# Cross-attention to cached context followed by group-routed mixture of experts

A Trainium2 kernel in raw Bass, and a series of changes to it. Each change is traced through the code, then its result is given.

The kernel runs 16 batches with four head groups each, 64 groups in all, and then eight chunks of mixture-of-experts work. In each group Tensor forms scores step by step over 13 key tiles in `st`, Activation takes exponentials, and Vector and Pool share the subtraction that leaves the low part of each split value, after which Tensor weighs the values into `op`. Between steps Tensor fills the two banks of `side` with numbered side jobs, which prepare the next groups' queries and maxima, project finished outputs and route tokens. Vector drains these jobs in the same order. Each queue runs in order, and semaphores such as `s_fill`, `s_drain`, `s_ex`, `s_lo` and `s_lo_pool` carry every dependence between queues.

## The inputs

The reference program's inputs, by name, type and shape:

~~~text
x: float32 [16, 256, 128]
ctx_768: float32 [16, 1601, 96]
L0_xattn_Wq: float32 [128, 1024]
L0_xattn_Wk: float32 [96, 1024]
L0_xattn_Wv: float32 [96, 1024]
L0_xattn_Wo: float32 [1024, 128]
L0_xattn_bo: float32 [128]
L0_ffn_router_weight: float32 [32, 128]
L0_ffn_router_bias: float32 [32]
L0_ffn_gate_w: float32 [32, 64, 128]
L0_ffn_up_w: float32 [32, 64, 128]
L0_ffn_down_w: float32 [32, 128, 64]
L0_ffn_shared_gate_w: float32 [128, 128]
L0_ffn_shared_up_w: float32 [128, 128]
L0_ffn_shared_down_w: float32 [128, 128]
~~~

## The kernel

This version passes the check below. Parts that the changes do not touch are left out, as marked.

~~~python
from contextlib import ExitStack
import concourse.bass as bass
from concourse import mybir
ALU = mybir.AluOpType
ACT = mybir.ActivationFunctionType
AX = mybir.AxisListType
F32 = mybir.dt.float32
F32R = mybir.dt.float32r
P = 128
BANK = 512
TOP_K, N_EGROUP, TOPK_EGROUP, ROUTE_SCALE = 4, 4, 2, 2.5
EPS = 1e-5
BIG = 1e30
def xattn_moe(nc, x, ctx_keys, ctx_turned, last_keys, attn_w, bo, router_wT, router_b, moe_w, w_rows, r_rows, out):
    T, D = x.shape[1], x.shape[2]
    B, DC, KEYS = ctx_turned.shape
    NC = KEYS - 1
    NQ = T * P // B
    DH, H = 64, 16
    E = router_wT.shape[1]
    NP = moe_w.shape[1]
    SCALE = float(DH) ** -0.5
    assert D == P and NQ == 2 * P and E == 32 and NP == E // 2 + 1
    GH = 4
    GQ = GH * NQ
    NGB = H // GH
    NG = B * NGB
    FULL = NC // P
    TAIL = NC - FULL * P
    S = FULL + 1
    MAXW = NC // 4
    NT = GQ // P
    NM = 4 * NT
    NCH = T // 4
    OW = DC + 1
    assert TAIL == P // 2 and NC % 4 == 0
    stack = ExitStack()
    with stack:
        def sb(where, name, shape, dt=F32):
            return where.enter_context(nc.sbuf_tensor(name, shape, dt))
        def sem(name):
            return stack.enter_context(nc.semaphore(name))
# ... lines 43 to 50 left out
            B_raw = sb(whole, "B_raw", [P, NGB, 3, P])
        B_lo = sb(stack, "B_lo", [P, NGB, 3, P], F32R)
        oT = sb(stack, "oT", [OW, GQ])
        r_rep = sb(stack, "r_rep", [DC, GQ])
        o_hi = sb(stack, "o_hi", [P, 3, NQ], F32R)
        with ExitStack() as whole:
            o_all = sb(whole, "o_all", [P, 3, NQ])
        o_lo = sb(stack, "o_lo", [P, 3, NQ], F32R)
        y_sum = sb(stack, "y_sum", [P, NQ])
        den = sb(stack, "den", [GQ // 16, 2, 16])
        inverse = sb(stack, "inverse", [GQ // 16, 16])
        rwT = sb(stack, "rwT", [P, E])
        rb_rows = sb(stack, "rb_rows", [P, E])
        earlier = sb(stack, "earlier", [P, N_EGROUP, N_EGROUP])
        power = sb(stack, "power", [P, 4])
        stats = sb(stack, "stats", [P, 4, 6])
        moments = sb(stack, "moments", [P, 4, 2])
        var_eps = sb(stack, "var_eps", [P, 4])
        rstd = sb(stack, "rstd", [P, 4])
        xn = sb(stack, "xn", [P, 4, D])
        x2f = sb(stack, "x2f", [P, 2 * P])
        e_row = sb(stack, "e_row", [NT, 2, P])
        last_T = sb(stack, "last_T", [OW, B])
        B_sum = sb(stack, "B_sum", [OW, D])
        B_rest = sb(stack, "B_rest", [DC, D])
        spare = sb(stack, "spare", [P, 1])
# ... lines 77 to 130 left out
        st = stack.enter_context(nc.psum_tensor("st", [P, 2, 2, BANK], F32))
        op = stack.enter_context(nc.psum_tensor("op", [P, 2, BANK], F32))
        side = stack.enter_context(nc.psum_tensor("side", [P, 2, BANK], F32))
# ... lines 134 to 186 left out
        s_oe = sem("output_kept")
        s_rc = sem("denominators_inverted")
        s_wh = sem("moe_weights_hi_kept")
        s_wl = sem("moe_weights_lo_kept")
# ... lines 191 to 198 left out
        s_hd = sem("hidden_made")
        s_hh = sem("hidden_hi_kept")
        s_hl = sem("hidden_lo_kept")
        s_dn = sem("hidden_projected")
        s_yk = sem("turned_output_kept")
        s_yt = sem("output_turned_back")
        s_fin = sem("chunk_finished")
        s_out = sem("chunk_stored")
        both = lambda t: t.rearrange("p a b -> p (a b)")
        PLACES = {2: ("MM", "MM"), 3: ("MM", "M"), 4: ("MM", "MM"), 5: ("MM", "M"), 6: ("MM", "M"),
                  7: ("MM", "MM"), 8: ("MM", "MM"), 9: ("MM", "MM"), 10: ("MM", "M"), 11: ("", "T"),
                  12: ("", "", "ZQQ")}
        EXTRA = {1: {3: "V", 5: "U"}, 2: {5: "L", 3: "N"}, 3: {5: "R"}}
        KINDS = "MULNRZVTQ"
        JOBS0 = 6
        J0_X, J0_Q, J0_Q1, J0_T = 0, 1, 3, 5
        def places(g):
            i = g % NGB
            drop = {0: "Z", 1: "V", NG - 2: "LQ", NG - 1: "MTQ"}.get(g, "")
            at = {t: (ab[0], ab[1] + EXTRA.get(i, {}).get(t, ""), *ab[2:]) for t, ab in PLACES.items()}
            return {t: tuple("".join(o for o in part if o not in drop) for part in ab) for t, ab in at.items()}
        order = ["".join("".join(parts) for parts in places(g).values()) for g in range(NG)]
        first_job = [JOBS0 + sum(len(o) for o in order[:g]) for g in range(NG + 1)]
        JOBS_END = first_job[NG]
        def jobs_at(g):
            return {kind: [first_job[g] + j for j, o in enumerate(order[g]) if o == kind] for kind in KINDS}
        def turns(body):
            for b in range(B):
                for i in range(NGB):
                    body(b, i, b * NGB + i)
        def bank(j):
            return side[:, j % 2, :]
        HALF = 6
        def tile_of(s):
            return s if s < HALF else FULL if s == HALF else s - 1
        def step_of(tile):
            return tile if tile < HALF else tile + 1
        def rows(s):
            return TAIL if s == HALF else P
        DT = DC // 3
        def stacked(tile, n, banks):
            return [(tile[:, n, 0:2, 0:DC], banks[:, :, 0:DC]),
                    (tile[:, n, 2, 0:DC], banks[:, 0, DC:2 * DC]),
                    (tile[:, n, :, DC:P], banks[:, 1, DC:2 * DC].rearrange("p (k m) -> p k m", k=3))]
        def unstacked(tile, where, k):
            last = slice(3 * NQ, GQ)
            if k == 0:
                return [(tile[0:DC, 0:BANK], where[0:DC, :]),
                        (tile[0:DT, last], where[DC:P, 0:NQ]),
                        (tile[DT:2 * DT, last], where[DC:P, NQ:BANK])]
            return [(tile[0:DC, BANK:3 * NQ], where[0:DC, 0:NQ]),
                    (tile[2 * DT:DC, last], where[DC:P, 0:NQ])]
        POOL_STEPS = (3, 5, 7, 9, 12)
        DVE_STEPS = tuple(s for s in range(S) if s not in POOL_STEPS)
        def slot(s):
            return 3 if s == HALF else tile_of(s) % 3
        def wait_rest(eng, g, s):
            if s < 0:
                g, s = g - 1, s + S
            if g >= 0:
                mine, done = (POOL_STEPS, s_lo_pool) if s in POOL_STEPS else (DVE_STEPS, s_lo)
                eng.wait_ge(done, g * len(mine) + mine.index(s) + 1)
        PIECES = (slice(0, 3), slice(3, 6), slice(6, 9), slice(9, 13))
        def hslot(g):
            return g % 4
        block = stack.enter_context(nc.Block())
        @block.sync
        def _(sp):
            sp.dma_start(x1[:, 2:4, :], x[:, 0:2, :]).then_inc(s_x, 16)
            sp.dma_start(aw[:, 0:2, :], attn_w[:, 0:2, :]).then_inc(s_w[0], 16)
            sp.dma_start(keys_tur[:, :], ctx_turned[0]).then_inc(s_tur, 16)
            sp.dma_start(aw[:, 2:4, :], attn_w[:, 2:4, :]).then_inc(s_w[1], 16)
            sp.dma_start(keys_nat[:, :, :], ctx_keys[0]).then_inc(s_nat, 16)
            sp.dma_start(aw[:, 4:8, :], attn_w[:, 4:8, :]).then_inc(s_w[2], 16)
            sp.wait_ge(s_const, 1)
            sp.dma_start(B_sum[DC:OW, :], bo).then_inc(s_bo, 16)
            sp.dma_start(last_T[:, :], last_keys).then_inc(s_bo, 16)
            sp.dma_start(x1[:, 4:T + 2, :], x[:, 2:T, :]).then_inc(s_xr, 16)
            sp.dma_start(rwT[:, :], router_wT).then_inc(s_rl, 16)
            sp.dma_start(rb_rows[:, :], router_b.to_broadcast([P, E])).then_inc(s_rl, 16)
            def load_context(batch, pieces_split):
                sp.wait_ge(s_v, pieces_split)
                sp.dma_start(keys_tur[:, :], ctx_turned[batch]).then_inc(s_tur, 16)
                sp.dma_start(keys_nat[:, :, :], ctx_keys[batch]).then_inc(s_nat, 16)
            def send_max_row(used, slot):
                sp.wait_ge(s_drain, used)
                sp.dma_start(qT_hi[slot][DC:OW, :].bitcast(F32).rearrange("o (a b) -> o a b", b=P),
                             m_row[:, :].bitcast(F32)).then_inc(s_ml, 16)
            def send_denominators(g):
                sp.wait_ge(s_el, g + 1)
                sp.dma_start(den[:, 1, :], e_row[:, g % 2, :].rearrange("a (c d) -> a c d", d=16)).then_inc(s_dl, 16)
                sp.wait_ge(s_oe, g + 1)
                sp.dma_start(den[:, 0, :], oT[DC:OW, :].rearrange("o (a b) -> o a b", b=16)).then_inc(s_dl, 16)
            def spread_inverted(g):
                sp.wait_ge(s_rc, 2 * g + 2)
                sp.dma_start(r_rows[g % 2].rearrange("(a b) -> a b", b=16), inverse[:, :]).then_inc(s_rd, 16)
                sp.wait_ge(s_rd, 16 * (g + 1))
                sp.wait_ge(s_on, g)
                sp.dma_start(r_rep[:, :], r_rows[g % 2:g % 2 + 1, :].to_broadcast([DC, GQ])).then_inc(s_rr, 16)
            load_context(1, NGB)
            send_max_row(J0_T + 1, 0)
            def load_moe_weights(part, lo, hi):
                sp.dma_start(gud_raw[:, lo:hi, :, :], moe_w[:, lo:hi, :, :]).then_inc(s_mw[part], 16)
            def store_routing(batch):
                sp.wait_ge(s_rw, batch + 1)
# ... lines 304 to 334 left out
            def store_output(c):
                sp.wait_ge(s_fin, c + 1)
                sp.dma_start(out[:, c * 4:c * 4 + 4, :], x1[:, c * 4 + 2:c * 4 + 6, :]).then_inc(s_out, 16)
# ... lines 338 to 357 left out
        def _(pool):
            steps = [0]
            def link(ins):
                steps[0] += 1
                ins.then_inc(s_plink, 1)
                pool.wait_ge(s_plink, steps[0])
            def deviations(count, which):
                pool.wait_ge(s_var, count)
                pool.tensor_tensor(rstd[:, which], var_eps[:, which], power[:, which], ALU.pow).then_inc(s_rstd, 1)
# ... lines 367 to 390 left out
            ins.then_inc(s_const, 1)
            pool.wait_ge(s_abk, 1)
            pool.tensor_tensor(A_lo[:, 1, :, :], A_raw[:, 1, :, :], A_hi[:, 1, :, :].bitcast(F32),
                               ALU.subtract).then_inc(s_Ap, 1)
            def shift(cols, tiles):
                n = tiles.stop - tiles.start
                pool.tensor_scalar(keys_tur[:, cols], keys_tur[:, cols], keys_tur[:, NC:KEYS], None, ALU.subtract)
                return pool.tensor_tensor(keys_nat[:, tiles, :], keys_nat[:, tiles, :],
                                          keys_nat[:, S:S + 1, :].to_broadcast([P, n, DC]), ALU.subtract)
# ... lines 400 to 415 left out
            for c in (2, 3):
                pool.wait_ge(s_abk, c)
                pool.tensor_tensor(A_lo[:, c, :, :], A_raw[:, c, :, :], A_hi[:, c, :, :].bitcast(F32),
                                   ALU.subtract).then_inc(s_Ap, 1)
            def piece_shifted(b, i, g):
                if i == 0:
                    pool.wait_ge(s_nat, 16 * (b + 2))
                    pool.wait_ge(s_tur, 16 * (b + 2))
                shift(slice(i * MAXW, (i + 1) * MAXW), PIECES[i]).then_inc(s_ss, 1)
            def piece_hi(b, i, g):
                other, cols = (b + 1) % 2, slice(i * MAXW, (i + 1) * MAXW)
                pool.wait_ge(s_ss, g + 2)
                if i == 0 and g:
                    pool.wait_ge(s_oe, g)
                pool.tensor_copy(cT_hi[other][0:DC, cols], keys_tur[:, cols])
                pool.tensor_copy(v_hi[other][:, PIECES[i], 0:DC], keys_nat[:, PIECES[i], :]).then_inc(s_sh, 1)
            def piece_lo(b, i, g):
                pool.wait_ge(s_sh, g + 2)
                split_lo((b + 1) % 2, slice(i * MAXW, (i + 1) * MAXW), PIECES[i]).then_inc(s_v, 1)
            def x2_rest(c):
                pool.wait_ge(s_xxh, c + 1)
                pool.tensor_tensor(x2_lo[:, c % 2, :], x2T[:, c * BANK:(c + 1) * BANK],
                                   x2_hi[:, c % 2, :].bitcast(F32), ALU.subtract).then_inc(s_xxl, 1)
            def body(b, i, g):
                for s in POOL_STEPS:
                    pool.wait_ge(s_ex, g * S + s + 1)
                    pool.tensor_tensor(p_lo[:, slot(s), :], p_full[:, (g * S + s) % 2, :],
                                       p_hi[:, slot(s), :].bitcast(F32), ALU.subtract).then_inc(s_lo_pool, 1)
                    if s == 12 and i == 1:
                        deviations(b + 2, slice(0, 4))
                    if s == 9 and g == 0:
                        pool.tensor_copy(B_hi[:, :, :, :], B_raw[:, :, :, :]).then_inc(s_Bh, 1)
                    if s == 9 and g == 1:
                        pool.wait_ge(s_bs, 1)
                        pool.wait_ge(s_Bh, 1)
                        pool.tensor_tensor(B_lo[:, :, :, :], B_raw[:, :, :, :], B_hi[:, :, :, :].bitcast(F32),
                                           ALU.subtract).then_inc(s_Bl, 1)
                    if b < B - 1 and s < 9:
                        {3: piece_shifted, 5: piece_hi, 7: piece_lo}[s](b, i, g)
                    elif g == NG - 1 and s == 7:
                        x2_rest(0)
            turns(body)
            for c in range(NCH):
                for q in range(NP):
                    g = c * NP + q
                    pool.wait_ge(s_hh, g + 1)
                    pool.tensor_tensor(h_lo[:, hslot(g), :], hid[:, hslot(g), :], h_hi[:, hslot(g), :].bitcast(F32),
                                       ALU.subtract).then_inc(s_hl, 1)
                    if c == 1 and q == 10:
                        deviations(B + 2, slice(2, 4))
                    if q == 9 and c + 1 < NCH:
                        x2_rest(c + 1)
        @block.tensor
        def _(pe):
            pe.wait_ge(s_id, 1)
            def turn_tokens(where, count, first):
                pe.wait_ge(s_xn, count)
                for t in range(2):
                    mm = pe.transpose(where[:, t * P:(t + 1) * P], xn[:, first + t, :], ident[:, :])
                mm.then_inc(s_fill, 1)
            def route_logits(where):
                for t in range(2):
                    mm = pe.matmul(where[:, t * E:(t + 1) * E], x2f[:, t * P:(t + 1) * P], rwT[:, :],
                                   start=True, stop=True)
                mm.then_inc(s_fill, 1)
            def multiply_weights(c, banks):
                k = c % 2
                for j in range(2):
                    r = slice(j * DH, (j + 1) * DH)
                    pe.matmul(banks[:, j, k * DC:(k + 1) * DC], aw[r, c, 0:P], aw[r, c, P:P + DC],
                              start=True, stop=True)
                for j in range(2):
                    r = slice(j * DH, (j + 1) * DH)
                    mm = pe.matmul(banks[0:DC, j, 2 * DC + k * P:2 * DC + (k + 1) * P],
                                   aw[r, c, P + DC:P + 2 * DC], aw[r, c, P + 2 * DC:448], start=True, stop=True)
                mm.then_inc(s_ab, 1)
            def project_queries(where, g, half, k):
                for block in ((0, 1), (2,))[k]:
                    o = where[:, block % 2 * NQ:(block % 2 + 1) * NQ]
                    pe.matmul(o, A_hi[:, g, block, :], x_hi[:, half, :], start=True, stop=False)
                    pe.matmul(o, A_hi[:, g, block, :], x_lo[:, half, :], start=False, stop=False)
                    mm = pe.matmul(o, A_lo[:, g, block, :], x_hi[:, half, :], start=False, stop=True)
                mm.then_inc(s_fill, 1)
            def max_scores(where, k, slot, par):
                tile, part = k % (NT), k // (NT)
                return pe.matmul(where[:, 0:MAXW], qT_hi[slot][0:DC, tile * P:(tile + 1) * P],
                                 cT_hi[par][0:DC, part * MAXW:(part + 1) * MAXW], start=True, stop=True)
            def turn_maxima(where):
                pe.transpose(where[0:NT, 0:P], m_neg[:, :], ident[:, :]).then_inc(s_fill, 1)
            def taken_off(where, batch):
                pe.matmul(where[:, 0:D], last_T[:, batch:batch + 1].to_broadcast([OW, P]), B_sum[:, :],
                          start=True, stop=True).then_inc(s_fill, 1)
            turn_tokens(bank(J0_X), 1, 0)
            pe.wait_ge(s_w[0], 16)
            multiply_weights(0, op)
            multiply_weights(1, op)
            pe.wait_ge(s_Al, 1)
            pe.wait_ge(s_drain, J0_X + 1)
            for k in range(2):
                project_queries(bank(J0_Q + k), 0, 0, k)
            pe.wait_ge(s_qh, 2)
            pe.wait_ge(s_ch, 1)
            for k in range(0, NM, 2):
                u = k // 2
                where = (st[:, 0], st[:, 1], op)[u % 3]
                if u >= 3:
                    pe.wait_ge(s_mxd, u - 2)
                elif u == 2:
                    pe.wait_ge(s_b0, 1)
                for j in range(2):
                    tile, part = u % (NT), u // (NT) * 2 + j
                    mm = pe.matmul(where[:, j, 0:MAXW], qT_hi[0][0:DC, tile * P:(tile + 1) * P],
                                   cT_hi[0][0:DC, part * MAXW:(part + 1) * MAXW], start=True, stop=True)
                mm.then_inc(s_mx, 1)
                if u in (3, 5, 7, 9):
                    c = (u + 1) // 2
                    if c == 2:
                        pe.wait_ge(s_drain, J0_Q + 2)
                        pe.wait_ge(s_w[1], 16)
                    elif c == 4:
                        pe.wait_ge(s_abk, 1)
                        pe.wait_ge(s_w[2], 16)
                    multiply_weights(c, side)
                if u == 11:
                    pe.wait_ge(s_abk, 2)
                    pe.wait_ge(s_Ap, 1)
                    for k1 in range(2):
                        project_queries(bank(J0_Q1 + k1), 1, 0, k1)
            pe.wait_ge(s_mxd, NM // 2 - 2)
            multiply_weights(6, st[:, 1])
            multiply_weights(7, st[:, 1])
            pe.wait_ge(s_mc, 1)
            pe.wait_ge(s_drain, J0_T - 1)
            turn_maxima(bank(J0_T))
            def scores(n, s, slot, par):
                tile = tile_of(s)
                keys = slice(tile * P, tile * P + P)
                halves = [slice(j * BANK, (j + 1) * BANK) for j in range(2)]
                into = st[:, (n + s) % 2]
                for j in range(2):
                    pe.matmul(into[:, j, :], cT_hi[par][:, keys], qT_hi[slot][:, halves[j]], start=True, stop=False)
# ... lines 557 to 563 left out
            def weigh(s, par):
                tile = tile_of(s)
                halves = [slice(j * BANK, (j + 1) * BANK) for j in range(2)]
                for j in range(2):
                    pe.matmul(op[0:OW, j, :], v_hi[par][:, tile, :], p_hi[:, slot(s), halves[j]],
                              start=(s == 0), stop=False)
                for j in range(2):
# ... lines 571 to 595 left out
            def turn_outputs(where):
                for t in range(2):
                    mm = pe.transpose(where[:, t * P:(t + 1) * P], y_sum[:, t * P:(t + 1) * P], ident[:, :])
                mm.then_inc(s_fill, 1)
            def body(b, i, g):
# ... lines 601 to 603 left out
                made = dict.fromkeys(KINDS, 0)
                def side_jobs(kinds):
                    for kind in kinds:
                        k = made[kind]
                        j = place[kind][k]
                        made[kind] += 1
                        where = bank(j)
                        pe.wait_ge(s_drain, j - 1)
                        if kind == "M":
                            if k == 0:
                                pe.wait_ge(s_qh, 2 * g + 4)
                            if i == NGB - 1 and k in (0, 3 * NT):
                                pe.wait_ge(s_sh, g + (1 if k == 0 else 2))
                            max_scores(where, k, (i + 1) % 2, next_par).then_inc(s_fill, 1)
                        elif kind == "L":
                            turn_tokens(where, b + 2, 0)
                        elif kind == "N":
                            turn_tokens(where, b + 2, 2)
                        elif kind == "R":
                            route_logits(where)
                        elif kind == "U":
                            if b == 0:
                                pe.wait_ge(s_bs, 1)
                                pe.wait_ge(s_bo, 32)
                            taken_off(where, b)
                        elif kind == "Z":
                            project_outputs(where, g - 1)
                        elif kind == "V":
                            pe.wait_ge(s_drain, jobs_at(g - 1)["Z"][0] + 1)
                            turn_outputs(where)
                        elif kind == "T":
                            pe.wait_ge(s_mc, g + 2)
                            turn_maxima(where)
                        else:
                            project_queries(where, (i + 2) % NGB, (g + 2) // NGB % 2, k)
# ... lines 639 to 644 left out
                def pv(s):
                    if s == 0 and g:
                        pe.wait_ge(s_oe, g)
                    wait_rest(pe, g, s)
                    if s == HALF:
                        weigh_half(par)
                    else:
                        weigh(s, par)
                at = places(g)
                for t in range(2, S):
                    qk(t)
                    side_jobs(at[t][0])
                    pv(t - 2)
                    side_jobs(at[t][1])
                pv(S - 2)
                side_jobs(at[S - 1][2])
                if g == NG - 1:
                    pv(S - 1)
                    return
                pe.wait_ge(s_ml, 16 * (g + 2))
                pe.wait_ge(s_ex, n + (S - 1))
                if i == NGB - 1:
                    pe.wait_ge(s_v, NGB * (b + 2))
                scores(n + S, 0, (i + 1) % 2, next_par)
                pe.wait_ge(s_ex, n + S)
                scores(n + S, 1, (i + 1) % 2, next_par)
                pv(S - 1)
            pe.wait_ge(s_v, NGB)
            pe.wait_ge(s_const, 2)
# ... lines 674 to 678 left out
            turns(body)
            gate_ps, up_ps = st[:, 0], st[:, 1]
            def three(o, hi_w, lo_w, hi_x, lo_x, start=True, stop=True):
                pe.matmul(o, hi_w, hi_x, start=start, stop=False)
                pe.matmul(o, hi_w, lo_x, start=False, stop=False)
                return pe.matmul(o, lo_w, hi_x, start=False, stop=stop)
# ... lines 685 to 694 left out
            def turn_output(c):
                pe.wait_ge(s_yk, c + 1)
                for t in range(4):
                    mm = pe.transpose(op[:, 1, t * P:(t + 1) * P], yT[:, t * P:(t + 1) * P], ident[:, :])
                mm.then_inc(s_yt, 1)
            def last_batch_jobs(q):
                where = side[:, 0, :]
                if q == 6:
                    pe.wait_ge(s_drain, JOBS_END)
                    project_outputs(where, NG - 1)
                elif q == 8:
                    pe.wait_ge(s_drain, JOBS_END + 1)
                    turn_outputs(where)
                elif q == 12:
                    pe.wait_ge(s_drain, JOBS_END + 2)
                    turn_tokens(where, B + 2, 2)
                elif q == 15:
                    pe.wait_ge(s_drain, JOBS_END + 3)
                    route_logits(where)
            for c in range(NCH):
# ... lines 715 to 741 left out
        def _(act):
            def tokens_hi(where, half, count):
                act.wait_ge(s_fill, count)
                act.activation(x_hi[:, half, :], where[:, 0:NQ], ACT.Copy).then_inc(s_xh, 1)
            def keep_x2(where, at):
                act.activation(x2T[:, at], where[:, 0:NQ], ACT.Copy).then_inc(s_x2, 1)
            def keep_exponentials(where, filled):
                act.wait_ge(s_fill, filled)
                act.activation(ex[:, :, :], where[:, 0:2 * E].rearrange("p (a b) -> p a b", b=E),
                               ACT.Exp, scale=-1.0).then_inc(s_ls, 1)
            def queries_hi(where, filled, k, slot):
                act.wait_ge(s_fill, filled)
                for into, made in unstacked(qT_hi[slot], where, k):
                    ins = act.activation(into, made, ACT.Copy)
                ins.then_inc(s_qh, 1)
# ... lines 757 to 782 left out
            for n in range(1, 3):
                keep_products(n, side).then_inc(s_abk, 1)
            for k in range(2):
                queries_hi(bank(J0_Q1 + k), J0_Q1 + k + 1, k, 1)
            keep_products(3, st[:, 1]).then_inc(s_abk, 1)
            act.wait_ge(s_Ap, 3)
            def keep_last(group, kept):
                act.wait_ge(s_drain, kept)
                if group >= 2:
                    act.wait_ge(s_rc, 2 * (group - 1))
                act.activation(e_row[:, group % 2, :], m_row[:, :].bitcast(F32), ACT.Exp, scale=SCALE).then_inc(s_el, 1)
            def keep_output(steps):
                act.wait_ge(s_pv, steps)
                act.wait_ge(s_on, steps // S - 1)
                act.activation(oT[:, :], both(op[0:OW]), ACT.Copy).then_inc(s_oe, 1)
            def divided_hi(g, projected):
                act.wait_ge(s_on, g + 1)
                if g:
                    act.wait_ge(s_drain, projected)
                act.activation(o_hi[:, :, :], o_all[:, :, :], ACT.Copy).then_inc(s_oh, 1)
            keep_last(0, J0_T + 1)
            def weights_hi(q):
                act.wait_ge(s_mw[0 if q < 4 else 1 if q < 10 else 2 if q < 16 else 3], 16)
                act.activation(gud_hi[:, q, :, :], gud_raw[:, q, :, :], ACT.Copy).then_inc(s_wh, 1)
            def x2_hi_of(c):
                act.wait_ge(s_x2, B + (c == NCH - 1))
                act.activation(x2_hi[:, c % 2, :], x2T[:, c * BANK:(c + 1) * BANK],
                               ACT.Copy).then_inc(s_xxh, 1)
            def body(b, i, g):
# ... lines 812 to 827 left out
                def low_half():
                    act.wait_ge(s_qk, n + HALF + 1)
                    act.activation(s_half[:, :], both(st[TAIL:P, (n + HALF) % 2]), ACT.Copy).then_inc(s_low, 1)
                exp(0)
                if g:
# ... lines 833 to 865 left out
            def hidden_hi(g):
                act.wait_ge(s_hd, g + 1)
                if g >= 4:
                    act.wait_ge(s_dn, g - 3)
                act.activation(h_hi[:, hslot(g), :], hid[:, hslot(g), :], ACT.Copy).then_inc(s_hh, 1)
            def keep_output_T(c):
                act.wait_ge(s_dn, c * NP + NP)
                act.activation(yT[:, :], op[:, 0, :], ACT.Copy).then_inc(s_yk, 1)
            for c in range(NCH):
                for q in range(NP):
# ... lines 876 to 883 left out
                    else:
                        into = act_g[:, :]
                        if c:
                            act.wait_ge(s_hd, g - NP + 1)
                    act.activation(into, st[:, 0, g % 2, :], ACT.Silu).then_inc(s_si, 1)
                    if g:
                        hidden_hi(g - 1)
# ... lines 891 to 902 left out
        def _(dve):
            steps = [0]
            def link(ins):
                steps[0] += 1
                ins.then_inc(s_link, 1)
                dve.wait_ge(s_link, steps[0])
            def carry():
                dve.memset(spare[:, :], 0.0)
            def first_stats(tiles, first):
                for q, tile in enumerate(tiles):
                    ins = dve.bn_stats(stats[:, first + q, :], x1[:, tile, :])
                link(ins)
            def last_stats(tiles, first):
# ... lines 916 to 919 left out
                which = slice(first, first + len(tiles))
                dve.tensor_scalar(var_eps[:, which], moments[:, which, 1], EPS, None, ALU.add).then_inc(s_var, 1)
            def normalise(tiles, first, count):
                dve.wait_ge(s_rstd, count)
# ... lines 924 to 927 left out
            def tokens_lo(where, half, count):
                dve.wait_ge(s_xh, count)
                dve.tensor_tensor(x_lo[:, half, :], where[:, 0:NQ], x_hi[:, half, :].bitcast(F32),
                                  ALU.subtract).then_inc(s_drain, 1)
            def keep_x2f(where, count):
                dve.wait_ge(s_x2, count)
                dve.tensor_copy(x2f[:, :], where[:, 0:NQ]).then_inc(s_drain, 1)
            def queries_lo(where, count, k, slot):
                dve.wait_ge(s_qh, count)
                high = unstacked(qT_hi[slot], where, k)
                for (into, made), (kept, _) in zip(unstacked(qT_lo[slot], where, k), high):
                    ins = dve.tensor_tensor(into, made, kept.bitcast(F32), ALU.subtract)
                ins.then_inc(s_drain, 1)
            def combine_max():
                dve.tensor_reduce(m_neg[:, :], m_part[:, :, :], AX.X,
                                  ALU.max, negate=True).then_inc(s_mc, 1)
            def keep_max_rows(where, filled):
                dve.wait_ge(s_fill, filled)
                dve.tensor_copy(m_row[:, :], where[0:NT, 0:P]).then_inc(s_drain, 1)
            def invert_denominators(g):
                dve.wait_ge(s_dl, 32 * (g + 1))
                dve.tensor_reduce(inverse[:, :], den[:, :, :].rearrange("p t q -> p q t"), AX.X, ALU.add).then_inc(s_rc, 1)
                dve.wait_ge(s_rc, 2 * g + 1)
                dve.reciprocal(inverse[:, :], inverse[:, :]).then_inc(s_rc, 1)
            def divide_first(g):
                dve.wait_ge(s_rr, 16 * (g + 1))
                dve.tensor_tensor(o_all[0:DC, :, :].rearrange("p k t -> p (k t)"), oT[0:DC, 0:3 * NQ],
                                  r_rep[:, 0:3 * NQ], ALU.mult)
            def divide_last(g):
                for k in range(3):
                    third = slice(k * DT, (k + 1) * DT)
                    ins = dve.tensor_tensor(o_all[DC:P, k, :], oT[third, 3 * NQ:GQ], r_rep[third, 3 * NQ:GQ], ALU.mult)
                ins.then_inc(s_on, 1)
            def divided_lo(g):
                dve.wait_ge(s_oh, g + 1)
                dve.tensor_tensor(o_lo[:, :, :], o_all[:, :, :], o_hi[:, :, :].bitcast(F32),
                                  ALU.subtract).then_inc(s_ol, 1)
            def add_outputs(where, filled, g):
                dve.wait_ge(s_fill, filled)
                if g % NGB:
                    dve.tensor_tensor(y_sum[:, :], where[:, 0:NQ], y_sum[:, :], ALU.add).then_inc(s_drain, 1)
                else:
                    dve.tensor_copy(y_sum[:, :], where[:, 0:NQ]).then_inc(s_drain, 1)
            def add_batch(where, filled, tiles):
                dve.wait_ge(s_fill, filled)
                dve.tensor_tensor(x1[:, tiles, :], where[:, 0:NQ].rearrange("p (t d) -> p t d", t=2),
                                  x1[:, tiles, :], ALU.add).then_inc(s_drain, 1)
            def add_taken_off(where, filled, tiles):
                dve.wait_ge(s_fill, filled)
                plus = where[:, 0:D].rearrange("p (t d) -> p t d", t=1).to_broadcast([P, 2, D])
                dve.tensor_tensor(x1[:, tiles, :], plus, x1[:, tiles, :], ALU.add).then_inc(s_drain, 1)
            one = lambda t: t.rearrange("p t (g a) -> p t g a", a=1)
            square = [P, 2, N_EGROUP, N_EGROUP]
            def exponentials_seen(count):
                dve.wait_ge(s_ls, count)
                dve.memset(spare[:, :], 0.0).then_inc(s_drain, 1)
            def route_sigmoid():
                link(dve.tensor_scalar(ra[:, :, :], ex[:, :, :], 1.0, None, ALU.add))
# ... lines 986 to 1047 left out
            for u in range(NM // 2):
# ... lines 1049 to 1054 left out
                dve.tensor_reduce(m_part[:, tile, part:part + 2], where[:, :, 0:MAXW], AX.X,
                                  ALU.max).then_inc(s_mxd, 1)
            dve.wait_ge(s_mxd, NM // 2)
            combine_max()
            keep_max_rows(bank(J0_T), J0_T + 1)
# ... lines 1060 to 1062 left out
            def weights_lo(q):
                dve.wait_ge(s_wh, q + 1)
                dve.tensor_tensor(gud_lo[:, q, :, :], gud_raw[:, q, :, :],
                                  gud_hi[:, q, :, :].bitcast(F32), ALU.subtract).then_inc(s_wl, 1)
            def body(b, i, g):
# ... lines 1068 to 1070 left out
                def lo(s):
                    if s in DVE_STEPS:
                        m = rows(s)
                        dve.wait_ge(s_ex, n + (s + 1))
                        into_lo = p_hi[TAIL:P, slot(s), :] if s == HALF else p_lo[:, slot(s), :]
                        dve.tensor_tensor(into_lo, p_full[0:m, (n + s) % 2, :],
                                          p_hi[0:m, slot(s), :].bitcast(F32), ALU.subtract).then_inc(s_lo, 1)
                def sum_half():
                    dve.wait_ge(s_low, g + 1)
                    dve.tensor_tensor(s_half[:, :], both(st[0:TAIL, (n + HALF) % 2]), s_half[:, :],
                                      ALU.add).then_inc(s_sum, 1)
                def side_jobs(kinds):
                    for kind in kinds:
                        k = made[kind]
                        j = place[kind][k]
                        made[kind] += 1
                        where, filled = bank(j), j + 1
                        if kind == "M":
                            dve.wait_ge(s_fill, filled)
                            dve.tensor_reduce(m_part[:, k % NT, k // NT:k // NT + 1], where[:, 0:MAXW], AX.X, ALU.max).then_inc(s_drain, 1)
                            if k == NM - 1:
                                dve.wait_ge(s_drain, filled)
                                combine_max()
                        elif kind == "L":
                            tokens_lo(where, (b + 1) % 2, b + 3)
                        elif kind == "N":
                            keep_x2f(where, b + 1)
                        elif kind == "U":
                            add_taken_off(where, filled, slice(2 * b + 2, 2 * b + 4))
                        elif kind == "R":
                            exponentials_seen(b + 1)
                        elif kind == "Z":
                            add_outputs(where, filled, g - 1)
                        elif kind == "V":
                            add_batch(where, filled, slice(2 * b, 2 * b + 2))
                        elif kind == "T":
                            dve.wait_ge(s_ml, 16 * (g + 1))
                            dve.wait_ge(s_el, g + 1)
                            keep_max_rows(where, filled)
                        else:
                            queries_lo(where, 2 * g + 4 + k + 1, k, i % 2)
                def batch_stats():
                    if place["V"]:
                        dve.wait_ge(s_drain, place["V"][0] + 1)
                    first_stats(tiles[2:], 2)
                    last_stats(tiles, 0)
                def early_steps():
# ... lines 1118 to 1123 left out
                    else:
                        route_sigmoid()
                def late_steps(group):
                    if group % NGB == 1:
                        route_groups()
                    elif group % NGB == 2:
                        route_weights(group // NGB - 2)
                    elif group % NGB == 3:
                        route_scores()
                tiles = [2 * b + q for q in (4, 5, 0, 1)]
                at = places(g)
                lo(0)
                for t in range(2, S):
                    if t == S - 1:
                        lo(t - 1)
                        lo(t)
                        if i == 1:
                            batch_stats()
                        elif g:
                            late_steps(g - 1)
                        side_jobs(at[t][0])
                    elif t == HALF:
                        side_jobs(at[t][0])
                        lo(t - 1)
                        sum_half()
                    elif t == S - 2:
                        lo(t - 1)
                        if g:
                            divided_lo(g - 1)
                        side_jobs(at[t][0])
                    elif t == S - 3 and g:
                        side_jobs(at[t][0])
                        divide_first(g - 1)
                        divide_last(g - 1)
                    else:
                        side_jobs(at[t][0])
                        lo(t - 1)
                    side_jobs(at[t][1])
                    if g and t == 4:
                        invert_denominators(g - 1)
                    if g == NG - 1:
                        for q in (2 * t - 4, 2 * t - 3):
                            if q < NP:
                                weights_lo(q)
                side_jobs(at[S - 1][2])
                early_steps()
                if g == NG - 1:
                    late_steps(g)
                if g == 0:
                    link(dve.tensor_reduce(B_sum[0:DC, :], B_raw[0:DC, :, :, :].rearrange("p i k d -> p d (i k)"), AX.X,
                                           ALU.add))
                    for k in range(3):
                        ins = dve.tensor_reduce(B_rest[k * DT:(k + 1) * DT, :],
                                                B_raw[DC:P, :, k, :].rearrange("p i d -> p d i"), AX.X, ALU.add)
                    link(ins)
                    dve.tensor_tensor(B_sum[0:DC, :], B_sum[0:DC, :], B_rest[:, :], ALU.add).then_inc(s_bs, 1)
            turns(body)
            def add_output(c):
                dve.wait_ge(s_yt, c + 1)
                tiles = slice(c * 4 + 2, c * 4 + 6)
                dve.tensor_tensor(x1[:, tiles, :], op[:, 1, :].rearrange("p (a b) -> p a b", b=P),
                                  x1[:, tiles, :], ALU.add).then_inc(s_fin, 1)
            for c in range(NCH):
                for q in range(NP):
# ... lines 1188 to 1213 left out
                    elif c == 1:
# ... lines 1215 to 1222 left out
                        elif q == 9:
                            add_batch(where, JOBS_END + 2, slice(T, T + 2))
                            dve.wait_ge(s_drain, JOBS_END + 2)
                            first_stats((T, T + 1), 2)
                            last_stats((T, T + 1), 2)
# ... lines 1228 to 1243 left out
def kernel(**inputs):
# ... lines 1245 to 1274 left out
    args = [nc.dram_tensor("in_" + name, a.shape, F32, kind="ExternalInput").ap() for name, a in laid.items()]
    out = nc.dram_tensor("out_x", (P, 32, P), F32, kind="ExternalOutput").ap()
    w_rows = nc.dram_tensor("w_rows", (8, 32, 512), F32, kind="Internal").ap()
    r_rows = nc.dram_tensor("r_rows", (2, 1024), F32, kind="Internal").ap()
# ... lines 1279 to 1282 left out
~~~

## The check

Each version is built for the chip and then run in the instruction-level simulator with its race detector on. The run must end, and the outputs must be finite and agree with the reference within bounds. A version can fail by a data race (a PSUM bank conflict among them), a semaphore race, a deadlock, NaN or inf, wrong values, a read of memory that it has not written, or a refusal by the build. The simulator fills memory that was never written with NaN and refuses most reads of bytes that still belong to an earlier tile.

## Change 1, to the kernel above

~~~diff
--- before.py
+++ after.py
@@ -205,9 +205,9 @@
         s_fin = sem("chunk_finished")
         s_out = sem("chunk_stored")
         both = lambda t: t.rearrange("p a b -> p (a b)")
-        PLACES = {2: ("MM", "MM"), 3: ("MM", "M"), 4: ("MM", "MM"), 5: ("MM", "M"), 6: ("MM", "M"),
-                  7: ("MM", "MM"), 8: ("MM", "MM"), 9: ("MM", "MM"), 10: ("MM", "M"), 11: ("", "T"),
-                  12: ("", "", "ZQQ")}
+        PLACES = {2: ("MM", "M"), 3: ("MM", "M"), 4: ("MM", "MM"), 5: ("MM", "M"), 6: ("MM", "M"),
+                  7: ("MM", "MM"), 8: ("MM", "MM"), 9: ("MM", "MM"), 10: ("MM", "MM"), 11: ("", "T"),
+                  12: ("Z", "Q", "Q")}
         EXTRA = {1: {3: "V", 5: "U"}, 2: {5: "L", 3: "N"}, 3: {5: "R"}}
         KINDS = "MULNRZVTQ"
         JOBS0 = 6
@@ -441,7 +441,7 @@
                     pool.wait_ge(s_ex, g * S + s + 1)
                     pool.tensor_tensor(p_lo[:, slot(s), :], p_full[:, (g * S + s) % 2, :],
                                        p_hi[:, slot(s), :].bitcast(F32), ALU.subtract).then_inc(s_lo_pool, 1)
-                    if s == 12 and i == 1:
+                    if s == 11 and i == 1:
                         deviations(b + 2, slice(0, 4))
                     if s == 9 and g == 0:
                         pool.tensor_copy(B_hi[:, :, :, :], B_raw[:, :, :, :]).then_inc(s_Bh, 1)
~~~

One "M" job moves from step 2 to step 10, "Z" and the two "Q" jobs spread over the three places of step 12, and the Pool condition for `deviations(b + 2, ...)` becomes `s == 11`. Two things are to be checked: whether `project_outputs` in its new place finds `o_hi` and `o_lo` complete, and whether the Pool loop over `POOL_STEPS` still raises `s_rstd` for each batch.

`divided_lo(g - 1)` stays in the Vector branch `t == S - 2`, step 11, and `divide_last(g - 1)`, whose `s_on` raise `divided_hi` awaits, stays at step 10. Vector drains "Z" at step 12, behind both, so no producer of `o_hi` or `o_lo` waits for the job in its new place. The diff leaves `project_outputs` itself alone, and the "M" jobs still number 32. Nothing breaks here.

`POOL_STEPS` is still `(3, 5, 7, 9, 12)`, and Pool's body runs `for s in POOL_STEPS`. The value 11 never occurs, so `deviations(b + 2, slice(0, 4))` is issued in none of the 16 batches. Each `deviations` call raises `s_rstd` by one, and numbering from `b + 2` leaves it at 1 when batch 0 needs 2.

`normalise` on Vector opens with `dve.wait_ge(s_rstd, count)` and stands at 2. The in-order Vector queue then raises neither `s_lo` nor `s_drain`, so Tensor stops in `wait_rest` or at `s_drain`, scores and `s_ex` stop, and Pool stops too. The remaining printed call, `deviations(B + 2, slice(2, 4))`, lies behind `turns(body)` on Pool. Every queue waits: a deadlock.

Verdict: it deadlocks.

Result: the version deadlocked.

~~~text
DeadlockException: Deadlock detected!
simulate(): machine quiescent with 66 timeline(s) still parked — deadlock:
  core 0 I-1114: parked on SemWait { wait: SyncWait { sync_type: semaphore, id: 154, ant_name: Some("probabilities_made"), wait_mode: sem_ge_imm, wait_value: Some(30), wait_reg: None }, receive_overhead_ns: 35 }
  core 0 I-1115: parked on DeviceAcquire { device: Engine { engine: Pool, component: WAIT_STAGE }, role: OTHER, parts: DeviceParts { mask: 65535, mode: 0 } }
  core 0 I-1116: parked on DeviceAcquire { device: Engine { engine: Pool, component: WAIT_STAGE }, role: OTHER, parts: DeviceParts { mask: 65535, mode: 0 } }
  core 0 I-1118: parked on DeviceAcquire { device: Engine { engine: Pool, component: WAIT_STAGE }, role: OTHER, parts: DeviceParts { mask: 65535, mode: 0 } }
[cut]
~~~

## Change 2, to the kernel above

~~~diff
--- before.py
+++ after.py
@@ -57,8 +57,7 @@
             o_all = sb(whole, "o_all", [P, 3, NQ])
         o_lo = sb(stack, "o_lo", [P, 3, NQ], F32R)
         y_sum = sb(stack, "y_sum", [P, NQ])
-        den = sb(stack, "den", [GQ // 16, 2, 16])
-        inverse = sb(stack, "inverse", [GQ // 16, 16])
+        den = sb(stack, "den", [NT, P])
         rwT = sb(stack, "rwT", [P, E])
         rb_rows = sb(stack, "rb_rows", [P, E])
         earlier = sb(stack, "earlier", [P, N_EGROUP, N_EGROUP])
@@ -205,9 +204,9 @@
         s_fin = sem("chunk_finished")
         s_out = sem("chunk_stored")
         both = lambda t: t.rearrange("p a b -> p (a b)")
-        PLACES = {2: ("MM", "MM"), 3: ("MM", "M"), 4: ("MM", "MM"), 5: ("MM", "M"), 6: ("MM", "M"),
-                  7: ("MM", "MM"), 8: ("MM", "MM"), 9: ("MM", "MM"), 10: ("MM", "M"), 11: ("", "T"),
-                  12: ("", "", "ZQQ")}
+        PLACES = {2: ("MM", "M"), 3: ("MM", "M"), 4: ("MM", "MM"), 5: ("MM", "M"), 6: ("MM", "M"),
+                  7: ("MM", "MM"), 8: ("MM", "MM"), 9: ("MM", "MM"), 10: ("MM", "MM"), 11: ("", "T"),
+                  12: ("Z", "Q", "Q")}
         EXTRA = {1: {3: "V", 5: "U"}, 2: {5: "L", 3: "N"}, 3: {5: "R"}}
         KINDS = "MULNRZVTQ"
         JOBS0 = 6
@@ -248,7 +247,7 @@
                         (tile[DT:2 * DT, last], where[DC:P, NQ:BANK])]
             return [(tile[0:DC, BANK:3 * NQ], where[0:DC, 0:NQ]),
                     (tile[2 * DT:DC, last], where[DC:P, 0:NQ])]
-        POOL_STEPS = (3, 5, 7, 9, 12)
+        POOL_STEPS = (3, 5, 7, 9, 11)
         DVE_STEPS = tuple(s for s in range(S) if s not in POOL_STEPS)
         def slot(s):
             return 3 if s == HALF else tile_of(s) % 3
@@ -285,13 +284,11 @@
                 sp.dma_start(qT_hi[slot][DC:OW, :].bitcast(F32).rearrange("o (a b) -> o a b", b=P),
                              m_row[:, :].bitcast(F32)).then_inc(s_ml, 16)
             def send_denominators(g):
-                sp.wait_ge(s_el, g + 1)
-                sp.dma_start(den[:, 1, :], e_row[:, g % 2, :].rearrange("a (c d) -> a c d", d=16)).then_inc(s_dl, 16)
                 sp.wait_ge(s_oe, g + 1)
-                sp.dma_start(den[:, 0, :], oT[DC:OW, :].rearrange("o (a b) -> o a b", b=16)).then_inc(s_dl, 16)
+                sp.dma_start(den[:, :], oT[DC:OW, :].rearrange("o (a b) -> o a b", b=P)).then_inc(s_dl, 16)
             def spread_inverted(g):
                 sp.wait_ge(s_rc, 2 * g + 2)
-                sp.dma_start(r_rows[g % 2].rearrange("(a b) -> a b", b=16), inverse[:, :]).then_inc(s_rd, 16)
+                sp.dma_start(r_rows[g % 2].rearrange("(a b) -> a b", b=P), den[:, :]).then_inc(s_rd, 16)
                 sp.wait_ge(s_rd, 16 * (g + 1))
                 sp.wait_ge(s_on, g)
                 sp.dma_start(r_rep[:, :], r_rows[g % 2:g % 2 + 1, :].to_broadcast([DC, GQ])).then_inc(s_rr, 16)
@@ -441,7 +438,7 @@
                     pool.wait_ge(s_ex, g * S + s + 1)
                     pool.tensor_tensor(p_lo[:, slot(s), :], p_full[:, (g * S + s) % 2, :],
                                        p_hi[:, slot(s), :].bitcast(F32), ALU.subtract).then_inc(s_lo_pool, 1)
-                    if s == 12 and i == 1:
+                    if s == 11 and i == 1:
                         deviations(b + 2, slice(0, 4))
                     if s == 9 and g == 0:
                         pool.tensor_copy(B_hi[:, :, :, :], B_raw[:, :, :, :]).then_inc(s_Bh, 1)
@@ -657,10 +654,10 @@
                     pv(t - 2)
                     side_jobs(at[t][1])
                 pv(S - 2)
-                side_jobs(at[S - 1][2])
                 if g == NG - 1:
                     pv(S - 1)
                     return
+                side_jobs(at[S - 1][2])
                 pe.wait_ge(s_ml, 16 * (g + 2))
                 pe.wait_ge(s_ex, n + (S - 1))
                 if i == NGB - 1:
@@ -945,10 +942,11 @@
                 dve.wait_ge(s_fill, filled)
                 dve.tensor_copy(m_row[:, :], where[0:NT, 0:P]).then_inc(s_drain, 1)
             def invert_denominators(g):
-                dve.wait_ge(s_dl, 32 * (g + 1))
-                dve.tensor_reduce(inverse[:, :], den[:, :, :].rearrange("p t q -> p q t"), AX.X, ALU.add).then_inc(s_rc, 1)
+                dve.wait_ge(s_dl, 16 * (g + 1))
+                dve.wait_ge(s_el, g + 1)
+                dve.tensor_tensor(den[:, :], den[:, :], e_row[:, g % 2, :], ALU.add).then_inc(s_rc, 1)
                 dve.wait_ge(s_rc, 2 * g + 1)
-                dve.reciprocal(inverse[:, :], inverse[:, :]).then_inc(s_rc, 1)
+                dve.reciprocal(den[:, :], den[:, :]).then_inc(s_rc, 1)
             def divide_first(g):
                 dve.wait_ge(s_rr, 16 * (g + 1))
                 dve.tensor_tensor(o_all[0:DC, :, :].rearrange("p k t -> p (k t)"), oT[0:DC, 0:3 * NQ],
@@ -1135,13 +1133,9 @@
                 lo(0)
                 for t in range(2, S):
                     if t == S - 1:
+                        side_jobs(at[t][0])
                         lo(t - 1)
                         lo(t)
-                        if i == 1:
-                            batch_stats()
-                        elif g:
-                            late_steps(g - 1)
-                        side_jobs(at[t][0])
                     elif t == HALF:
                         side_jobs(at[t][0])
                         lo(t - 1)
@@ -1161,6 +1155,10 @@
                     side_jobs(at[t][1])
                     if g and t == 4:
                         invert_denominators(g - 1)
+                    if i == 1 and t == S - 2:
+                        batch_stats()
+                    elif g and t == S - 2:
+                        late_steps(g - 1)
                     if g == NG - 1:
                         for q in (2 * t - 4, 2 * t - 3):
                             if q < NP:
~~~

The denominators are summed with `e_row` and inverted in place in a reshaped `den`, side jobs and Vector steps are reordered, and Pool takes step 11 instead of 12. Two things are to be checked: whether `den` and `e_row` are refilled only after their last readers finish, and whether the waits in `wait_rest` and the reordered queues can all be met with the new `POOL_STEPS`.

`send_denominators(g + 1)` refills `den` after `s_oe` reaches g + 2. `keep_output` gives that raise only once `s_on` is g + 1, which `divide_last(g)` sets after `divide_first(g)` has waited for the `r_rep` DMA. That DMA is issued after `s_rd` reaches 16(g + 1), the full count of the DMA that read `den`. `keep_last` rewrites row `group % 2` of `e_row` once `s_rc` is 2(group - 1), a count that includes the add and the reciprocal of group - 2. `dve.wait_ge(s_rc, 2 * g + 1)` separates these two. Both refills come after the last read.

`POOL_STEPS` keeps five members and `DVE_STEPS` becomes (0, 1, 2, 4, 6, 8, 10, 12). `wait_rest` asks 5g + 5 for step 11 and 8g + 8 for step 12, and Pool's loop and `lo(12)` supply them. Tensor issues `qk(12)` before "Z", and Vector finishes `lo(10)`, `divided_lo(g - 1)` and "T" before draining "Z". The first "Q" needs "T" drained, the second "Z". Pool waits for `s_var` after its step-11 raise. Group `NG - 1` drops "Q", so the early return skips an empty place.

Verdict: it passes the check.

Result: the version passed the check.

## Change 3, on top of change 2

~~~diff
--- before.py
+++ after.py
@@ -524,23 +524,24 @@
                     mm = pe.matmul(where[:, j, 0:MAXW], qT_hi[0][0:DC, tile * P:(tile + 1) * P],
                                    cT_hi[0][0:DC, part * MAXW:(part + 1) * MAXW], start=True, stop=True)
                 mm.then_inc(s_mx, 1)
-                if u in (3, 5, 7, 9):
-                    c = (u + 1) // 2
-                    if c == 2:
-                        pe.wait_ge(s_drain, J0_Q + 2)
-                        pe.wait_ge(s_w[1], 16)
-                    elif c == 4:
-                        pe.wait_ge(s_abk, 1)
-                        pe.wait_ge(s_w[2], 16)
-                    multiply_weights(c, side)
-                if u == 11:
-                    pe.wait_ge(s_abk, 2)
+                if u == 3:
+                    pe.wait_ge(s_drain, J0_Q + 2)
+                    pe.wait_ge(s_w[1], 16)
+                    multiply_weights(2, side)
+                elif u == 5:
+                    multiply_weights(3, side)
+                elif u == 11:
+                    pe.wait_ge(s_abk, 1)
                     pe.wait_ge(s_Ap, 1)
                     for k1 in range(2):
                         project_queries(bank(J0_Q1 + k1), 1, 0, k1)
+            pe.wait_ge(s_w[2], 16)
             pe.wait_ge(s_mxd, NM // 2 - 2)
-            multiply_weights(6, st[:, 1])
-            multiply_weights(7, st[:, 1])
+            multiply_weights(4, st[:, 1])
+            multiply_weights(5, st[:, 1])
+            pe.wait_ge(s_mxd, NM // 2 - 1)
+            multiply_weights(6, op)
+            multiply_weights(7, op)
             pe.wait_ge(s_mc, 1)
             pe.wait_ge(s_drain, J0_T - 1)
             turn_maxima(bank(J0_T))
~~~

In the prologue, `multiply_weights` for 4 and 5 moves after the loop into `st[:, 1]`, 6 and 7 go to `op`, and the waits around them change. Two things are to be checked: whether the `s_mxd` waits leave `st[:, 1]` and `op` fully read before they are overwritten, and whether each `keep_products` call reads the banks where its products now lie.

The loop runs u from 0 to 15 with `(st[:, 0], st[:, 1], op)[u % 3]`. The last use of `st[:, 1]` is u = 13 and of `op` is u = 14. Vector raises `s_mxd` once for each u in order, so `NM // 2 - 2` = 14 covers u = 13 and `NM // 2 - 1` = 15 covers u = 14. Both targets are fully read before products overwrite them.

Slab n of the weight products comes from `multiply_weights` 2n and 2n + 1. The diff edits only the Tensor queue. Activation still calls `keep_products(n, side)` for n = 1 and 2, then `keep_products(3, st[:, 1])`.

Products 4 and 5 now never enter `side`. It holds products 2 and 3 until `project_queries` at u = 11 writes into `bank(3)` and `bank(4)`, which are its two banks. Slab 2 is therefore kept from foreign data. Slab 3 is taken from `st[:, 1]`, where 4 and 5 are written, while 6 and 7 lie in `op`, which no call for slab 3 reads. `A_raw` and `B_raw` are wrong for two of the four head groups in every batch, so the output values are wrong.

Verdict: it gives wrong values.

Result: the version gave wrong values.

~~~text
output 0 (16, 256, 128): relative error 3.348e+00 (under 2e-2 is asked for); farthest at (8, 2, 25): 93.23148345947266 for -6.7979865074157715
~~~
